# A change to a kernel

A Trainium2 kernel in raw Bass. Each change is traced through the code before it is run; then its result is given, and at the end why.

## The inputs

From the reference program:

~~~python
kernel_name = 'mk_sandwich_d1_jaxref_r4_5beb32'
_drawn_inputs = setup_inputs
def setup_inputs(seed: int=0):
    np.random.seed(seed)
    _w = jnp.asarray
    def _L0_attn_setup():
        import jax, jax.numpy as jnp
        import numpy as np
        B, S, D = (2, 512, 256)
        H, P = (16, 64)
        NUM_OUT = 256
        key = jax.random.key(seed)
        ks = jax.random.split(key, 9)
        sc = 0.05
        return {'x': jax.random.normal(ks[0], (B, S, D), jnp.float32), 'q_w': jax.random.normal(ks[1], (H, P, D), jnp.float32) * sc, 'q_b': jax.random.normal(ks[2], (H, 1, P), jnp.float32) * sc, 'k_w': jax.random.normal(ks[3], (H, P, D), jnp.float32) * sc, 'k_b': jax.random.normal(ks[4], (H, 1, P), jnp.float32) * sc, 'v_w': jax.random.normal(ks[5], (H, P, D), jnp.float32) * sc, 'v_b': jax.random.normal(ks[6], (H, 1, P), jnp.float32) * sc, 'l_w': jax.random.normal(ks[7], (NUM_OUT, P * H), jnp.float32) * sc, 'l_b': jax.random.normal(ks[8], (1, NUM_OUT), jnp.float32) * sc}
    _L0_attn_in = _L0_attn_setup()
    def _L0_ffn_setup():
        import jax, jax.numpy as jnp
        import numpy as np
        DIM = 256
        def _reference_tuple_inner(x, W_r, W_k, W_v, mu_r, mu_k):
            B, T, C = x.shape
            x_prev = jnp.concatenate([jnp.zeros((B, 1, C), x.dtype), x[:, :-1, :]], axis=1)
            xr = mu_r * x + (1.0 - mu_r) * x_prev
            xk = mu_k * x + (1.0 - mu_k) * x_prev
            r = jax.nn.sigmoid(jnp.einsum('btc,dc->btd', xr, W_r))
            k = jnp.einsum('btc,dc->btd', xk, W_k)
            k_act = jnp.square(jax.nn.relu(k))
            out = r * jnp.einsum('btc,dc->btd', k_act, W_v)
            new_state = x[:, -1, :]
            return (out, new_state)
        key = jax.random.key(seed)
        ks = jax.random.split(key, 6)
        B, T, C = (8, 512, DIM)
        x = jax.random.normal(ks[0], (B, T, C), dtype=jnp.float32)
        s = 1.0 / np.sqrt(C)
        W_r = jax.random.uniform(ks[1], (C, C), jnp.float32, -s, s)
        W_k = jax.random.uniform(ks[2], (C, C), jnp.float32, -s, s)
        W_v = jax.random.uniform(ks[3], (C, C), jnp.float32, -s, s)
        mu_r = jax.random.uniform(ks[4], (C,), jnp.float32)
        mu_k = jax.random.uniform(ks[5], (C,), jnp.float32)
        return {'x': x, 'W_r': W_r, 'W_k': W_k, 'W_v': W_v, 'mu_r': mu_r, 'mu_k': mu_k}
    _L0_ffn_in = _L0_ffn_setup()
    _d = {'L0_attn_x': _L0_attn_in['x'], 'L0_attn_q_w': _L0_attn_in['q_w'], 'L0_attn_q_b': _L0_attn_in['q_b'], 'L0_attn_k_w': _L0_attn_in['k_w'], 'L0_attn_k_b': _L0_attn_in['k_b'], 'L0_attn_v_w': _L0_attn_in['v_w'], 'L0_attn_v_b': _L0_attn_in['v_b'], 'L0_attn_l_w': _L0_attn_in['l_w'], 'L0_attn_l_b': _L0_attn_in['l_b'], 'L0_ffn_W_r': _L0_ffn_in['W_r'], 'L0_ffn_W_k': _L0_ffn_in['W_k'], 'L0_ffn_W_v': _L0_ffn_in['W_v'], 'L0_ffn_mu_r': _L0_ffn_in['mu_r'], 'L0_ffn_mu_k': _L0_ffn_in['mu_k']}
    _x0 = _d['L0_attn_x']
    _d['L0_attn_x'] = jax.random.normal(jax.random.fold_in(jax.random.key(seed), 1), (8, 1024, 256), dtype=_x0.dtype)
    del _x0
    return _d
def setup_inputs(seed=0):
    import zlib
    import numpy as np
    out = dict(_drawn_inputs(seed))
    spreads = {}
    factors = {}
    for name, (base, spread) in spreads.items():
        noise = np.random.default_rng([zlib.crc32(name.encode()), seed]).standard_normal(out[name].shape)
        drawn = base * np.exp(spread * noise) if base else spread * noise
        out[name] = jnp.asarray(drawn.astype(out[name].dtype))
    for name, factor in factors.items():
        out[name] = (out[name] * factor).astype(out[name].dtype)
    return out
~~~

## The kernel

This version passes the check below. Parts that the changes do not touch are left out, as marked.

~~~python
from contextlib import ExitStack
import concourse.bass as bass
from concourse import mybir
F32 = mybir.dt.float32
F32R = mybir.dt.float32r
ALU = mybir.AluOpType
ACT = mybir.ActivationFunctionType
AX = mybir.AxisListType
P = 128
HALF = 512
EPS = 1e-5
def attention_ffn_block(nc, x, wqk, bqk, wv, vb, wl, lb, ffn, mu, out, v_scr, c_scr):
    tokens, D = x.shape
    PAIRS = wqk.shape[0] - 1
    HP = PAIRS * P
    Dh = P // 2
    S = 1024
    B = tokens // S
    KT = S // P
    DC = D // P
    SLOTS = B * PAIRS
    assert PAIRS == 8 and KT == 8 and DC == 2 and S == 2 * HALF and B >= 3
    x_tiles = x.rearrange("(n p) d -> n p d", p=P)
# ... lines 24 to 26 left out
    with ExitStack() as ctx:
        def sb(name, shape, dt=F32):
            return ctx.enter_context(nc.sbuf_tensor(name, shape, dt))
        def sem(name):
            return ctx.enter_context(nc.semaphore(name))
# ... lines 32 to 35 left out
        q_st = sb("q_st", [P, 2, 2, S], F32R)
        k_st = sb("k_st", [P, 2, 2, S], F32R)
        k_sw = sb("k_sw", [P, 2, 2, S], F32R)
        e_ring = sb("e_ring", [P, 4, S])
        qk_f = sb("qk_f", [P, 2, HALF])
# ... lines 41 to 46 left out
        c_in = sb("c_in", [P, PAIRS, P])
        c_hi, c_lo = sb("c_hi", [P, PAIRS, P], F32R), sb("c_lo", [P, PAIRS, P], F32R)
# ... lines 49 to 52 left out
        att = sb("att", [P, D])
        x1 = sb("x1", [P, 2, D])
        y_t = sb("y_t", [P, DC, P + 1])
        mix = sb("mix", [P, 2, DC, P])
        mix_hi, mix_lo = sb("mix_hi", [P, 2, DC, P], F32R), sb("mix_lo", [P, 2, DC, P], F32R)
        k_sq = sb("k_sq", [P, DC, P])
        ka_hi, ka_lo = sb("ka_hi", [P, DC, P], F32R), sb("ka_lo", [P, DC, P], F32R)
        gate, ff = sb("gate", [P, D]), sb("ff", [P, D])
        l_bias = sb("l_bias", [P, D])
# ... lines 62 to 68 stand in the diff
        stats = sb("stats", [P, 4, 6])
        mean_var = sb("mean_var", [P, 4, 2])
# ... lines 71 to 75 left out
        score = [ctx.enter_context(nc.psum_tensor(f"score{h}", [P, S], F32)) for h in range(2)]
        context = ctx.enter_context(nc.psum_tensor("context", [P, S], F32))
        side = [ctx.enter_context(nc.psum_tensor(f"side{j}", [P, HALF], F32)) for j in range(2)]
        def sems(names):
            return [sem(n) for n in names.split()]
        bias_dma, wv_dma, wl_dma, ffn_dma, pool_ready, wv_high, wv_split, weights_high, weights_split = sems(
# ... lines 82 to 84 left out
        first_v_dma = sems("first_v_dma0 first_v_dma1")
        first_moments, first_power, first_norm, first_t, first_high, first_low, first_v, first_out = sems(
            "first_moments first_power first_norm first_t first_high first_low first_v first_out")
        scores_done, context_done, xn_transposed, v_done, qk_done = sems(
# ... lines 89 to 98 stand in the diff
        x_in_dma, w_raw_dma, x_res_dma, c_in_dma, v_pair_dma, v_out_dma, q_dma = sems(
            "x_in_dma w_raw_dma x_res_dma c_in_dma v_pair_dma v_out_dma q_dma")
# ... lines 101 to 107 stand in the diff
        AHEAD = {
            "pe": ((context_done, 2), (xn_transposed, 1), (v_done, 2), (qk_done, 4), (att_done, 1),
                   (y_transposed, 1), (ffr_done, 1), (ffv_done, 1)),
            "dve": ((in_step, len(IN)), (post_step, len(POST)), (mix_step, len(MIX)), (tail_step, 2 * len(TAIL))),
# ... lines 112 to 115 left out
        sp_passed, pool_passed, act_passed, dve_passed = sems("sp_passed pool_passed act_passed dve_passed")
        def exp_at(i, kt, h):
            return i * 16 + (kt * 2 + h + 3)
        def context_at(i, kt):
            return i * 8 + (kt + 3)
        def in_at(i, step):
            return i * len(IN) + (IN.index(step) + 1 + len(IN))
        def post_at(n, step):
            return n * len(POST) + (POST.index(step) + 1 + len(POST))
        def mix_at(n, step):
            return n * len(MIX) + (MIX.index(step) + 1 + len(MIX))
        def tail_at(n, step):
            return n * len(TAIL) + (TAIL.index(step) + 1 + 2 * len(TAIL))
        def ff_at(n, step):
            return n * len(FF) + (FF.index(step) + 1)
# ... lines 131 to 136 stand in the diff
        def qk_at(n, u):
            return n * 4 + (u + 5)
# ... lines 139 to 144 left out
        def walk(fori, first_tiles, slot, last_slot):
# ... lines 146 to 158 left out
            first = SLOTS - 8
            with fori(0, 3) as q:
                for par in range(2):
# ... lines 162 to 171 stand in the diff
            return slice(h * Dh, (h + 1) * Dh)
        raw = e_ring[:, :, :].rearrange("p a c -> p (a c)")
        raw_wl = raw[:, 0:2 * S].rearrange("p (g d) -> p g d", d=D)
        raw_ffn = raw[:, 2 * S:2 * S + 3 * DC * D].rearrange("p (w c) -> p w c", w=3)
        raw_x = raw[:, 2 * S:4 * S].rearrange("p (t d) -> p t d", d=D)
        def first_tile(t):
# ... lines 178 to 183 stand in the diff
            for s, n in AHEAD["sp"]:
                sp.sem_inc(s, n)
# ... lines 186 to 215 left out
            def move_k(n, par, c):
                sp.wait_ge(lo_done, lo_at(n, 2 + c))
                sp.sem_inc(sp_passed, 1)
                for dst, src in ((k_st, k_sw), (k_sw, k_st)):
                    sp.dma_start(dst[Dh:P, par, 0, halves(c)].bitcast(F32),
                                 src[0:Dh, par, 0, halves(c)].bitcast(F32)).then_inc(k_dma[c], 16)
                    sp.dma_start(dst[0:Dh, par, 1, halves(c)].bitcast(F32),
                                 src[Dh:P, par, 1, halves(c)].bitcast(F32)).then_inc(k_dma[c], 16)
            def load_post(n, par, stored):
                sp.wait_ge(tail_step, tail_at(n - 2, "out"))
                sp.sem_inc(sp_passed, 1)
                sp.dma_start(x1[:, par, :], x_tiles[n]).then_inc(x_res_dma, 16)
                sp.wait_ge(c_lo_done, n + 1)
                sp.sem_inc(sp_passed, 1)
                sp.wait_ge(c_out_dma, stored)
                sp.sem_inc(sp_passed, 1)
                sp.dma_start(c_in[:, :, :], c_scr_tiles[n]).then_inc(c_in_dma, 16)
            def first_tiles():
                load_w(0, 0)
                sp.wait_ge(wv_split, 1)
                sp.dma_start(e_ring[:, 0:2, :], wl).then_inc(wl_dma, 16)
                for t in range(KT):
                    sp.wait_ge(first_out, 2 * t + 2)
# ... lines 239 to 247 left out
                move_k(0, 0, 0)
            def slot(s):
                if s.pre:
# ... lines 251 to 259 stand in the diff
                    sp.sem_inc(sp_passed, 1)
                if s.more:
                    load_v(s.i + 1, 1 - s.par)
# ... lines 263 to 271 stand in the diff
            sp.wait_ge(c_out_dma, 16 * (SLOTS + 1))
        @block.gpsimd
        def _(pool):
# ... lines 275 to 278 left out
            pool.memset(not_first[:, :], 1.0)
            pool.memset(ident[:, :], 0.0).then_inc(pool_ready, 1)
# ... lines 281 to 287 stand in the diff
            def power(row, sem_, at, done, n):
                pool.wait_ge(sem_, at)
                pool.sem_inc(pool_passed, 1)
                pool.tensor_tensor(var_eps[:, row:row + 1], mean_var[:, row, 1:2], eps[:, :], ALU.add).then_inc(done, 1)
# ... lines 292 to 295 left out
            def split_w(n):
                pool.wait_ge(w_hi_done, n + 1)
                pool.sem_inc(pool_passed, 1)
                pool.wait_ge(qk_done, qk_at(n - 1, 3))
# ... lines 300 to 309 stand in the diff
                    pool.sem_inc(pool_passed, 1)
                for h, done in enumerate((lo_first, lo_done)):
                    rows = head_rows(h)
# ... lines 313 to 320 left out
            def scale_v(s, kt):
                pool.wait_ge(inv_done, s.i * 8 + (kt + 1))
                pool.sem_inc(pool_passed, 1)
                if kt == 0:
                    pool.wait_ge(v_pair_dma, s.i * 16 + 16)
                    pool.sem_inc(pool_passed, 1)
                pool.tensor_tensor(v_scaled[:, kt % 2, :].rearrange("p (h c) -> p h c", h=2),
                                   v_pair[:, s.par, kt, :].rearrange("p (h c) -> p h c", h=2),
# ... lines 329 to 335 stand in the diff
                low(c_lo[:, :, :], c_in[:, :, :], c_hi[:, :, :]).then_inc(c_lo_done, 1)
            def split_ka(n):
                pool.wait_ge(tail_step, tail_at(n, "high"))
                pool.sem_inc(pool_passed, 1)
                low(ka_lo[:, :, :], k_sq[:, :, :], ka_hi[:, :, :]).then_inc(ka_lo_done, 1)
            def split_mix(n):
                pool.wait_ge(mix_step, mix_at(n, "high"))
                pool.sem_inc(pool_passed, 1)
                low(mix_lo[:, :, :, :], mix[:, :, :, :], mix_hi[:, :, :, :]).then_inc(mix_lo_done, 1)
            def first_tiles():
                for g in range(2):
# ... lines 347 to 351 left out
                    pool.wait_ge(first_power, 2 * g + 1)
# ... lines 353 to 359 stand in the diff
            def power_att(n):
                power(LN_ATT, post_step, post_at(n, "mean"), rstd_att, n)
            def power_x1(n):
                power(LN_X1, post_step, post_at(n, "x1_mean"), rstd_x1, n)
            def power_ff(n):
                power(LN_FF, tail_step, tail_at(n, "mean"), rstd_ff, n)
            def slot(s):
# ... lines 367 to 405 stand in the diff
            for s, n in AHEAD["act"]:
                act.sem_inc(s, n)
            act.wait_ge(bias_dma, 64)
            act.activation(qk_bias[:, 0, :], qk_bias[:, 0, :], ACT.Copy, scale=Dh ** -0.5).then_inc(bias_ready, 1)
            act.wait_ge(bias_ready, 1)
            def high_w(n):
                act.wait_ge(w_raw_dma, n * 16 + 16)
                act.wait_ge(qk_done, qk_at(n - 1, 3))
                act.activation(w_hi[:, :, :], w_raw[:, :, :], ACT.Copy).then_inc(w_hi_done, 1)
            def keep_xt(i, buf, t):
                act.wait_ge(in_step, in_at(i, "low"))
                act.sem_inc(act_passed, 1)
                for dst, src in ((xt_hi, xn_hi), (xt_lo, xn_lo)):
                    last = act.activation(dst[:, buf, :, bass.ts(t, P)], src[:, :, :].bitcast(F32), ACT.Copy)
                last.then_inc(xt_done, 1)
            def full_qk(n, pair, u):
                act.wait_ge(qk_done, qk_at(n, u))
                act.wait_ge(lo_done, lo_at(n, u - 2))
                act.sem_inc(act_passed, 1)
# ... lines 425 to 435 stand in the diff
                    act.wait_ge(context_done, i * 8 + (kt + 1))
# ... lines 437 to 461 stand in the diff
                act.wait_ge(c_out_dma, i * 16 + 16)
                act.activation(c_out[:, :], context[:, :], ACT.Copy).then_inc(c_out_done, 1)
            def store_context(i, b, p):
                act.wait_ge(c_out_done, i + 2)
# ... lines 466 to 470 left out
            def first_tiles():
# ... lines 472 to 474 left out
                for t in range(KT):
                    act.wait_ge(first_t, t + 1)
                    act.activation(xt_hi[:, 0, :, bass.ts(t, P)],
                                   score[t % 2][:, 0:D].rearrange("p (c t) -> p c t", c=DC),
                                   ACT.Copy).then_inc(first_high, 1)
                act.wait_ge(wl_dma, 16)
                act.activation(wl_hi[:, :, :], raw_wl, ACT.Copy).then_inc(weights_high, 1)
# ... lines 482 to 491 stand in the diff
                exps(0, 0)
# ... lines 493 to 529 stand in the diff
        @block.vector
        def _(dve):
            for s, n in AHEAD["dve"]:
                dve.sem_inc(s, n)
            dve.memset(y_t[:, :, :], 0.0)
            def high(out, full):
                return dve.tensor_copy(out, full)
# ... lines 537 to 554 left out
            def in_split(i):
# ... lines 556 to 561 left out
                low(xn_lo[:, :, :], xn, xn_hi[:, :, :]).then_inc(in_step, 1)
            def in_v(i, c):
                dve.wait_ge(v_done, v_at(i, c))
                if c == 0:
# ... lines 566 to 576 stand in the diff
                    dve.reduce_max(neg_max[:, kt % 2, h:h + 1], score[h][:, :], AX.X,
                                   negate=True).then_inc(max_done, 1)
            def inverse(i, kt):
                dve.wait_ge(exp_done, exp_at(i, kt, 1))
                dve.reciprocal(e_inv[:, kt % 2, :], e_sum[:, kt % 2, :]).then_inc(inv_done, 1)
# ... lines 582 to 588 stand in the diff
                dve.tensor_tensor(att[:, :], side[0][:, 0:D], l_bias[:, :], ALU.add).then_inc(post_step, 1)
                moments(LN_ATT, att[:, :], post_step, post_at(n, "bias"), post_at(n, "stats"))
            def post_residual(n, par):
                dve.wait_ge(rstd_att, n * 2 + 2)
                normalise(att[:, :], att[:, :], LN_ATT).then_inc(post_step, 1)
                dve.wait_ge(x_res_dma, n * 16 + 16)
                dve.wait_ge(post_step, post_at(n, "norm"))
                dve.tensor_tensor(x1[:, par, :], att[:, :], x1[:, par, :], ALU.add).then_inc(post_step, 1)
                moments(LN_X1, x1[:, par, :], post_step, post_at(n, "x1"), post_at(n, "x1_stats"))
            def post_y(n, par):
                dve.wait_ge(rstd_x1, n * 2 + 2)
                normalise(att[:, :], x1[:, par, :], LN_X1).then_inc(post_step, 1)
            def post_mix(n):
                dve.wait_ge(y_step, y_at(n, 2))
                dve.wait_ge(ffr_done, n + 1)
                dve.tensor_tensor(mix[:, 1, :, :], y_t[:, :, 1:P + 1], y_t[:, :, 0:P],
                                  ALU.subtract).then_inc(mix_step, 1)
                dve.wait_ge(mix_step, mix_at(n, "diff"))
                for w in range(2):
                    for c in range(DC):
                        last = dve.scalar_tensor_tensor(mix[:, w, c, :], mix[:, 1, c, :], mu_sb[:, w, c:c + 1],
                                                        y_t[:, c, 0:P], ALU.mult, ALU.add)
                last.then_inc(mix_step, 1)
                dve.wait_ge(mix_step, mix_at(n, "mix"))
                high(mix_hi[:, :, :, :], mix[:, :, :, :]).then_inc(mix_step, 1)
            def tail_square(n):
                dve.wait_ge(ff_step, ff_at(n, "relu"))
                dve.tensor_tensor(k_sq[:, :, :], k_sq[:, :, :], k_sq[:, :, :], ALU.mult).then_inc(tail_step, 1)
                dve.wait_ge(tail_step, tail_at(n, "square"))
                dve.wait_ge(ffv_done, n + 1)
                high(ka_hi[:, :, :], k_sq[:, :, :]).then_inc(tail_step, 1)
# ... lines 620 to 630 stand in the diff
                normalise(ff[:, :], ff[:, :], LN_FF).then_inc(tail_step, 1)
                dve.wait_ge(tail_step, tail_at(n, "norm"))
                dve.tensor_tensor(ff[:, :], ff[:, :], x1[:, par, :], ALU.add).then_inc(tail_step, 1)
            def first_tiles():
# ... lines 635 to 655 left out
                for t in range(KT):
# ... lines 657 to 660 left out
                    for c in range(2):
                        dve.wait_ge(first_v, 2 * t + c + 1)
                        dve.tensor_tensor((v_out, c_out)[t % 2][:, halves(c)], first_bank(t, c),
                                          v_bias[:, halves(c)], ALU.add).then_inc(first_out, 1)
                dve.wait_ge(weights_high, 2)
# ... lines 666 to 690 stand in the diff
                        maxima(s.i, kt + 1)
                    elif s.more:
                        maxima(s.i + 1, 0)
# ... lines 694 to 728 stand in the diff
        @block.tensor
# ... lines 730 to 739 stand in the diff
                         for t in ((a_hi, b_hi), (a_hi, b_lo), (a_lo, b_hi))]
                for k, (a, b) in enumerate(terms):
                    mm = pe.matmul(out, a, b, start=first and k == 0, stop=last and k == len(terms) - 1)
                return mm
            def transpose_xn(i):
                take(0, (in_step, in_at(i, "low")))
                pe.wait_ge(in_step, in_at(i, "norm"))
                for c in range(DC):
                    mm = pe.transpose(side[0][:, bass.ts(c, P)], x_n[:, bass.ts(c, P)], ident[:, :])
# ... lines 749 to 755 left out
            def project_qk(n, u):
                take(1, (f_done, f_at(n, u)))
                if u == 0:
                    pe.wait_ge(w_lo_done, n + 2)
                    pe.wait_ge(xt_done, (n // 8) * 8 + 1)
                w = slice((u // 2) * P, (u // 2) * P + P)
                buf = (n // 8) % 2
                split_product(side[1][:, :],
                              [(w_hi[:, k, w], w_lo[:, k, w], xt_hi[:, buf, k, halves(u % 2)],
                                xt_lo[:, buf, k, halves(u % 2)]) for k in range(DC)]).then_inc(qk_done, 1)
# ... lines 766 to 778 left out
            def weighted(i, kt):
# ... lines 780 to 782 left out
                for c in range(2):
                    for h in range(2):
                        mm = pe.matmul(context[head_rows(h), halves(c)], v_scaled[:, kt % 2, head_rows(h)],
                                       e_ring[:, (2 * kt + h) % 4, halves(c)], start=kt == 0, stop=kt == KT - 1)
# ... lines 787 to 823 stand in the diff
                pe.wait_ge(pool_ready, 2)
                def first_transpose(t):
                    pe.wait_ge(first_norm, KT + t + 1)
                    if t >= 2:
                        pe.wait_ge(first_low, t - 1)
                    for c in range(DC):
                        mm = pe.transpose(score[t % 2][:, bass.ts(c, P)], first_tile(t)[:, bass.ts(c, P)], ident[:, :])
# ... lines 831 to 834 left out
                for t in range(KT):
                    pe.wait_ge(first_low, t + 1)
                    for c in range(2):
                        if t >= 2:
                            pe.wait_ge(first_out, 2 * (t - 2) + c + 1)
                        split_product(first_bank(t, c),
                                      [(xt_hi[:, 0, k, bass.ts(t, P)], xt_lo[:, 0, k, bass.ts(t, P)],
                                        wv_hi[:, k, halves(c)], wv_lo[:, k, halves(c)])
# ... lines 843 to 895 stand in the diff
    import concourse.bacc as bacc
# ... lines 897 to 899 left out
    B, S, D = x.shape
    H, Dh, _ = f["attn_q_w"].shape
# ... lines 902 to 928 left out
~~~

## The check

Each version is built for the chip and then run in the instruction-level simulator with its race detector on. The run must end, and the outputs must be finite and agree with the reference within bounds. A version can fail by a data race, a semaphore race, a deadlock, NaN or inf, wrong values, a read of memory that it has not written, or a refusal by the build. The simulator fills memory that was never written with NaN and refuses most reads of bytes that still belong to an earlier tile. The race detector takes semaphore waits and drains, with what follows from them, as order. Queue order serves between TensorE's matmuls and transposes, except in the row-tile case below; on another engine it does not order a compute instruction's write after an earlier compute instruction's read, whatever the distance. It also counts as data races, when nothing orders them, two engines on one PSUM bank and 32-partition quadrant, reads included; two matmuls from different row tiles of one tiling mode into one bank and quadrant; and two Pool instructions in which different Q7 cores both read or both write the same 16 partitions, the cores being counted from each operand's start partition. A wait on an engine's compute instruction covers its earlier compute instructions. Most reads of SBUF or PSUM bytes last written under another tensor's name are refused, padding included.

## Change 1, to the kernel above

~~~diff
--- before.py
+++ after.py
@@ -62,7 +62,7 @@
         ident = sb("ident", [P, P])
         qk_bias = sb("qk_bias", [P, 2, PAIRS + 1])
         mu_sb = sb("mu_sb", [P, 2, DC])
-        not_first = sb("not_first", [P, KT])
+        not_first = sb("not_first", [P, KT + 1])
         neg_half = sb("neg_half", [P, 1])
         neg_max = sb("neg_max", [P, 2, 2])
         e_sum, e_inv = sb("e_sum", [P, 2, 2]), sb("e_inv", [P, 2, 2])
@@ -89,10 +89,10 @@
             "scores_done context_done xn_transposed v_done qk_done")
         att_done, y_transposed, ffk_done, ffr_done, ffv_done = sems(
             "att_done y_transposed ffk_done ffr_done ffv_done")
-        max_done, inv_done, in_step, q_hi_done, post_step, mix_step, tail_step = sems(
-            "max_done inv_done in_step q_hi_done post_step mix_step tail_step")
-        exp_done, f_done, k_hi_done, w_hi_done, xt_done, y_step, ff_step, c_out_done = sems(
-            "exp_done f_done k_hi_done w_hi_done xt_done y_step ff_step c_out_done")
+        max_done, inv_done, in_step, c_hi_done, post_step, mix_step, tail_step = sems(
+            "max_done inv_done in_step c_hi_done post_step mix_step tail_step")
+        exp_done, f_done, hi_done, w_hi_done, xt_done, y_step, ff_step, c_out_done = sems(
+            "exp_done f_done hi_done w_hi_done xt_done y_step ff_step c_out_done")
         v_scaled_done, lo_first, lo_done, w_lo_done, c_lo_done, ka_lo_done, mix_lo_done = sems(
             "v_scaled_done lo_first lo_done w_lo_done c_lo_done ka_lo_done mix_lo_done")
         rstd_in, rstd_att, rstd_x1, rstd_ff = sems("rstd_in rstd_att rstd_x1 rstd_ff")
@@ -101,7 +101,7 @@
         k_dma = sems("k_dma0 k_dma1")
         c_out_dma, out_dma = sems("c_out_dma out_dma")
         IN = "stats mean norm high low v0 v1".split()
-        POST = "high bias stats mean norm x1 x1_stats x1_mean y".split()
+        POST = "bias stats mean norm x1 x1_stats x1_mean y".split()
         MIX = "diff mix high".split()
         TAIL = "square high gate product stats mean norm out".split()
         FF = "relu exp sum".split()
@@ -131,6 +131,8 @@
         def y_at(n, step):
             return n * 2 + step
         def f_at(n, u):
+            return n * 4 + (u + 1)
+        def hi_at(n, u):
             return n * 4 + (u + 1)
         def lo_at(n, u):
             return n * 4 + (u + 3)
@@ -162,10 +164,13 @@
                     slot(Slot(q * 2 + (first + par), B - 1, q * 2 + par, par, pre=False))
             slot(Slot(first + 6, B - 1, 6, 0, pre=False))
             slot(Slot(first + 7, B - 1, 7, 1, pre=False, qk=False, more=False))
-            with fori(0, KT // 2) as q:
+            last_slot(first, first - 1, None, 1)
+            with fori(0, 3) as q:
                 for par in range(2):
-                    last_slot(q * 2 + (first + par), q * 2 + (first + par - 1), par)
-            last_slot(None, SLOTS - 1, 0)
+                    last_slot(q * 2 + (first + 1 + par), q * 2 + (first + par), q * 2 + (first - 1 + par), par)
+            last_slot(first + 7, first + 6, first + 5, 0)
+            last_slot(None, SLOTS - 1, SLOTS - 2, 1)
+            last_slot(None, None, SLOTS - 1, 0)
         def halves(c):
             return slice(c * HALF, (c + 1) * HALF)
         def head_rows(h):
@@ -178,6 +183,9 @@
             return raw_x[:, t, :]
         def first_bank(t, c):
             return side[1 - c][:, :] if t % 2 else context[:, halves(c)]
+        SIDE0, SIDE1, LAST_K, LAST_R, LAST_Y = range(5)
+        banks = [side[0][:, :], side[1][:, :], context[:, 0:HALF], context[:, HALF:S], score[0][:, 0:HALF]]
+        OUT_PARTS = ((0, 2), (2, 5), (5, 8))
         block = ctx.enter_context(nc.Block())
         @block.sync
         def _(sp):
@@ -251,9 +259,9 @@
                     load_x(s.i)
                 if s.qk:
                     load_w(s.i + 1, s.p + 1)
-                move_k(s.i, s.par, 1)
                 if s.post:
                     load_post(s.i - 8, s.par, s.b * 128 + 16)
+                move_k(s.i, s.par, 1)
                 if s.pre:
                     store_v(s.i, s.b + 1, s.p)
                     sp.wait_ge(v_out_dma, s.i * 16 + 32)
@@ -263,9 +271,9 @@
                 if s.qk:
                     move_q(s.i + 1, 1 - s.par)
                     move_k(s.i + 1, 1 - s.par, 0)
-            def last_slot(n, o, par):
+            def last_slot(n, a, o, par):
                 if n is not None:
-                    load_post(n, par, 16 * SLOTS + 16)
+                    load_post(n, 1 - par, 16 * SLOTS + 16)
             walk(sp.Fori, first_tiles, slot, last_slot)
             sp.wait_ge(out_dma, 16 * (SLOTS + 1))
             sp.wait_ge(v_out_dma, 16 * (SLOTS - 7))
@@ -281,7 +289,7 @@
             pool.wait_ge(pool_ready, 1)
             pool.affine_select(out=ident[:, :], in_=ident[:, :], compare_op=ALU.not_equal, fill=1.0, base=0,
                                pattern=[[-1, P]], channel_multiplier=1)
-            pool.memset(not_first[:, 0:1], 0.0).then_inc(pool_ready, 1)
+            pool.memset(not_first[:, 1:2], 0.0).then_inc(pool_ready, 1)
             pool.wait_ge(pool_ready, 2)
             def low(out, full, high):
                 return pool.tensor_tensor(out, full, high.bitcast(F32), ALU.subtract)
@@ -300,10 +308,7 @@
                 pool.sem_inc(pool_passed, 1)
                 low(w_lo[:, :, :], w_raw[:, :, :], w_hi[:, :, :]).then_inc(w_lo_done, 1)
             def split_qk(n, par, u):
-                if u < 2:
-                    pool.wait_ge(q_hi_done, n * 2 + (u + 1))
-                else:
-                    pool.wait_ge(k_hi_done, n * 2 + (u - 1))
+                pool.wait_ge(hi_done, hi_at(n, u))
                 pool.sem_inc(pool_passed, 1)
                 if u == 0:
                     pool.wait_ge(q_dma, n * 32 + 32)
@@ -329,7 +334,7 @@
                                    e_inv[:, kt % 2, :].unsqueeze(2).broadcast_to([P, 2, Dh]),
                                    ALU.mult).then_inc(v_scaled_done, 1)
             def split_context(n):
-                pool.wait_ge(post_step, post_at(n, "high"))
+                pool.wait_ge(c_hi_done, n + 1)
                 pool.sem_inc(pool_passed, 1)
                 pool.wait_ge(att_done, n + 1)
                 pool.sem_inc(pool_passed, 1)
@@ -353,7 +358,7 @@
                     pool.tensor_tensor(first_rstd[:, tiles], first_eps[:, tiles], neg_half[:, :].broadcast_to([P, 4]),
                                        ALU.pow).then_inc(first_power, 1)
                 split_w(0)
-                for u in range(4):
+                for u in range(3):
                     split_qk(0, 0, u)
             def power_in(i):
                 power(LN_IN, in_step, in_at(i, "mean"), rstd_in, i)
@@ -367,39 +372,39 @@
                 n, o = s.i - 8, s.i - 9
                 for kt in range(KT):
                     scale_v(s, kt)
+                    if kt == 0 and s.tail:
+                        power_att(o)
                     if kt == 0 and s.pre:
                         power_in(s.i)
                     if kt == 0 and s.tail:
-                        split_mix(o)
+                        power_x1(o)
+                    if kt == 1:
+                        split_qk(s.i, s.par, 3)
                     if kt == 1 and s.qk:
                         split_w(s.i + 1)
-                    if kt == 2 and s.tail:
-                        split_ka(o)
                     if kt == 2 and s.post:
                         split_context(n)
-                    if kt == 5 and s.post:
-                        power_att(n)
+                    if kt == 3 and s.tail:
+                        split_mix(o)
+                    if kt == 5 and s.tail:
+                        split_ka(o)
                     if 3 <= kt <= 5 and s.qk:
                         split_qk(s.i + 1, 1 - s.par, kt - 3)
-                    if kt == 5 and s.post:
-                        power_x1(n)
                     if kt == 6 and s.tail:
                         power_ff(o)
-                    if kt == 7 and s.qk:
-                        split_qk(s.i + 1, 1 - s.par, 3)
-            def last_slot(n, o, par):
+            def last_slot(n, a, o, par):
+                if a is not None:
+                    power_att(a)
+                if o is not None:
+                    split_ka(o)
+                if a is not None:
+                    power_x1(a)
                 if n is not None:
                     split_context(n)
                 if o is not None:
-                    split_mix(o)
-                if n is not None:
-                    power_att(n)
-                if o is not None:
-                    split_ka(o)
-                if n is not None:
-                    power_x1(n)
-                if o is not None:
                     power_ff(o)
+                if a is not None:
+                    split_mix(a)
             walk(pool.Fori, first_tiles, slot, last_slot)
         @block.scalar
         def _(act):
@@ -425,11 +430,12 @@
                 act.activation(qk_f[:, u % 2, :], side[1][:, :], ACT.Identity,
                                bias=qk_bias[:, u // 2, bass.ds(pair, 1)],
                                scale=Dh ** -0.5 if u < 2 else 1.0).then_inc(f_done, 1)
-            def high_k(n, par, c):
-                act.wait_ge(f_done, f_at(n, 2 + c))
+            def high_qk(n, par, u):
+                act.wait_ge(f_done, f_at(n, u))
                 for h in range(2):
-                    last = act.activation(k_st[head_rows(h), par, h, halves(c)], qk_f[head_rows(h), c, :], ACT.Copy)
-                last.then_inc(k_hi_done, 1)
+                    last = act.activation((q_st, k_st)[u // 2][head_rows(h), par, h, halves(u % 2)],
+                                          qk_f[head_rows(h), u % 2, :], ACT.Copy)
+                last.then_inc(hi_done, 1)
             def exps(i, kt):
                 for h in range(2):
                     act.wait_ge(max_done, i * 16 + (kt * 2 + h + 1))
@@ -437,25 +443,25 @@
                     act.activation(e_ring[:, (2 * kt + h) % 4, :], score[h][:, :], ACT.Exp,
                                    bias=neg_max[:, kt % 2, h:h + 1],
                                    accum_out=e_sum[:, kt % 2, h:h + 1]).then_inc(exp_done, 1)
-            def ff_relu(n):
+            def ff_relu(n, bank):
                 act.wait_ge(ffk_done, n + 1)
                 act.wait_ge(ka_lo_done, n + 1)
-                act.activation(k_sq[:, :, :], side[1][:, 0:D].rearrange("p (c t) -> p c t", c=DC),
+                act.activation(k_sq[:, :, :], banks[bank][:, 0:D].rearrange("p (c t) -> p c t", c=DC),
                                ACT.Relu).then_inc(ff_step, 1)
-            def ff_gate(n):
+            def ff_gate(n, bank):
                 act.wait_ge(ffr_done, n + 2)
                 act.wait_ge(tail_step, tail_at(n - 1, "product"))
-                act.activation(gate[:, :], side[0][:, 0:D], ACT.Exp, scale=-1.0).then_inc(ff_step, 1)
+                act.activation(gate[:, :], banks[bank][:, 0:D], ACT.Exp, scale=-1.0).then_inc(ff_step, 1)
                 act.wait_ge(ff_step, ff_at(n, "exp"))
                 act.activation(gate[:, :], gate[:, :], ACT.Copy, bias=1.0).then_inc(ff_step, 1)
-            def keep_y(n, t):
+            def keep_y(n, t, bank):
                 act.wait_ge(mix_step, mix_at(n - 1, "mix"))
                 act.sem_inc(act_passed, 1)
                 act.activation(y_t[:, :, 0:1], y_t[:, :, P:P + 1], ACT.Copy,
                                scale=not_first[:, bass.ds(t, 1)]).then_inc(y_step, 1)
                 act.wait_ge(y_transposed, n + 2)
                 act.wait_ge(y_step, y_at(n, 1))
-                act.activation(y_t[:, :, 1:P + 1], side[1][:, 0:D].rearrange("p (c t) -> p c t", c=DC),
+                act.activation(y_t[:, :, 1:P + 1], banks[bank][:, 0:D].rearrange("p (c t) -> p c t", c=DC),
                                ACT.Copy).then_inc(y_step, 1)
             def keep_context(i):
                 act.wait_ge(context_done, context_at(i, 7))
@@ -482,10 +488,9 @@
                 act.wait_ge(ffn_dma, 16)
                 act.activation(ffn_hi[:, :, :, :].rearrange("p w c d -> p w (c d)"), raw_ffn,
                                ACT.Copy).then_inc(weights_high, 1)
-                for u in range(4):
+                for u in range(3):
                     full_qk(0, 0, u)
-                    if u >= 2:
-                        high_k(0, 0, u - 2)
+                    high_qk(0, 0, u)
                 act.wait_ge(weights_split, 1)
                 for d in first_v_dma:
                     act.wait_ge(d, 16 * KT // 2)
@@ -493,37 +498,36 @@
             def slot(s):
                 n, o = s.i - 8, s.i - 9
                 for kt in range(KT):
-                    if kt == 0 and s.qk:
-                        high_w(s.i + 1)
+                    if kt == 1:
+                        full_qk(s.i, s.p, 3)
+                        high_qk(s.i, s.par, 3)
                     if kt == 2 and s.tail:
-                        ff_gate(o)
-                    if kt == 2 and s.pre:
-                        keep_xt(s.i, (s.b + 1) % 2, s.p)
+                        keep_y(o, s.p, SIDE0)
+                    if kt == 4 and s.tail:
+                        ff_relu(o, SIDE0)
+                    if kt == 5 and s.tail:
+                        ff_gate(o, SIDE0)
                     if 3 <= kt <= 5 and s.qk:
                         full_qk(s.i + 1, s.p + 1, kt - 3)
-                    if kt == 5 and s.qk:
-                        high_k(s.i + 1, 1 - s.par, 0)
-                    if kt == 7 and s.qk:
-                        full_qk(s.i + 1, s.p + 1, 3)
-                        high_k(s.i + 1, 1 - s.par, 1)
-                    if kt == 7 and s.post:
-                        keep_y(n, s.p)
+                        high_qk(s.i + 1, 1 - s.par, kt - 3)
                     if kt < KT - 1:
                         exps(s.i, kt + 1)
                     elif s.more:
                         exps(s.i + 1, 0)
-                    if kt == 1 and s.tail:
-                        ff_relu(o)
+                    if kt == 1 and s.pre:
+                        keep_xt(s.i, (s.b + 1) % 2, s.p)
+                    if kt == 1 and s.qk:
+                        high_w(s.i + 1)
                 keep_context(s.i)
                 store_context(s.i, s.b, s.p)
                 if s.tail:
                     store_out(o)
-            def last_slot(n, o, par):
+            def last_slot(n, a, o, par):
                 if o is not None:
-                    ff_relu(o)
-                    ff_gate(o)
-                if n is not None:
-                    keep_y(n, n - (SLOTS - 8))
+                    ff_relu(o, LAST_K)
+                    ff_gate(o, LAST_R)
+                if a is not None:
+                    keep_y(a, a - (SLOTS - 9), LAST_Y)
                 if o is not None:
                     store_out(o)
             walk(act.Fori, first_tiles, slot, last_slot)
@@ -566,11 +570,6 @@
                     dve.wait_ge(v_out_dma, i * 16 + 16)
                 dve.tensor_tensor(v_out[:, halves(c)], side[1 - c][:, :], v_bias[:, halves(c)],
                                   ALU.add).then_inc(in_step, 1)
-            def high_q(n, par, u):
-                dve.wait_ge(f_done, f_at(n, u))
-                for h in range(2):
-                    last = high(q_st[head_rows(h), par, h, halves(u)], qk_f[head_rows(h), u, :])
-                last.then_inc(q_hi_done, 1)
             def maxima(i, kt):
                 for h in range(2):
                     dve.wait_ge(scores_done, i * 16 + (kt * 2 + h + 1))
@@ -582,7 +581,7 @@
             def post_high_context(n):
                 dve.wait_ge(c_in_dma, n * 16 + 16)
                 dve.wait_ge(att_done, n + 1)
-                high(c_hi[:, :, :], c_in[:, :, :]).then_inc(post_step, 1)
+                high(c_hi[:, :, :], c_in[:, :, :]).then_inc(c_hi_done, 1)
             def post_attention(n):
                 dve.wait_ge(att_done, n + 2)
                 dve.wait_ge(y_transposed, n + 1)
@@ -620,11 +619,11 @@
             def tail_gate(n):
                 dve.wait_ge(ff_step, ff_at(n, "sum"))
                 dve.reciprocal(gate[:, :], gate[:, :]).then_inc(tail_step, 1)
-            def tail_product(n):
+            def tail_product(n, bank):
                 dve.wait_ge(ffv_done, n + 2)
                 dve.wait_ge(out_dma, n * 16 + 16)
                 dve.wait_ge(tail_step, tail_at(n, "gate"))
-                dve.tensor_tensor(ff[:, :], side[0][:, 0:D], gate[:, :], ALU.mult).then_inc(tail_step, 1)
+                dve.tensor_tensor(ff[:, :], banks[bank][:, 0:D], gate[:, :], ALU.mult).then_inc(tail_step, 1)
                 moments(LN_FF, ff[:, :], tail_step, tail_at(n, "product"), tail_at(n, "stats"))
             def tail_out(n, par):
                 dve.wait_ge(rstd_ff, n * 2 + 2)
@@ -666,25 +665,27 @@
                 low(wl_lo[:, :, :], raw_wl, wl_hi[:, :, :])
                 low(ffn_lo[:, :, :, :].rearrange("p w c d -> p w (c d)"), raw_ffn,
                     ffn_hi[:, :, :, :].rearrange("p w c d -> p w (c d)")).then_inc(weights_split, 1)
-                for u in range(2):
-                    high_q(0, 0, u)
                 maxima(0, 0)
             def slot(s):
                 n, o = s.i - 8, s.i - 9
                 for kt in range(KT):
                     inverse(s.i, kt)
+                    if kt == 0 and s.tail:
+                        post_attention(o)
                     if kt == 0 and s.pre:
                         in_moments(s.i)
                     if kt == 1 and s.pre:
                         in_split(s.i)
+                    if kt == 1 and s.tail:
+                        post_y(o, 1 - s.par)
                     if kt == 2 and s.pre:
                         in_v(s.i, 0)
+                    if kt == 2 and s.post:
+                        post_high_context(n)
                     if kt == 3 and s.pre:
                         in_v(s.i, 1)
-                    if kt == 5 and s.post:
-                        post_attention(n)
-                    if kt == 6 and s.post:
-                        post_y(n, s.par)
+                    if kt == 6 and s.tail:
+                        tail_product(o, SIDE1)
                     if kt == 7 and s.tail:
                         tail_out(o, 1 - s.par)
                     if kt < KT - 1:
@@ -694,35 +695,30 @@
                     if kt == 0 and s.pre:
                         in_norm(s.i)
                     if kt == 0 and s.tail:
+                        post_residual(o, 1 - s.par)
+                    if kt == 2 and s.tail:
                         post_mix(o)
-                    if kt == 1 and s.tail:
+                    if kt == 4 and s.tail:
                         tail_square(o)
-                    if kt == 2 and s.post:
-                        post_high_context(n)
-                    if kt == 3 and s.tail:
+                    if kt == 5 and s.tail:
                         tail_gate(o)
-                    if 3 <= kt <= 4 and s.qk:
-                        high_q(s.i + 1, 1 - s.par, kt - 3)
-                    if kt == 5 and s.post:
-                        post_residual(n, s.par)
-                    if kt == 6 and s.tail:
-                        tail_product(o)
-            def last_slot(n, o, par):
+            def last_slot(n, a, o, par):
+                if a is not None:
+                    post_attention(a)
+                if o is not None:
+                    tail_square(o)
+                if a is not None:
+                    post_residual(a, par)
                 if n is not None:
                     post_high_context(n)
                 if o is not None:
-                    post_mix(o)
-                if n is not None:
-                    post_attention(n)
+                    tail_gate(o)
+                if a is not None:
+                    post_y(a, par)
                 if o is not None:
-                    tail_square(o)
-                    tail_gate(o)
-                if n is not None:
-                    post_residual(n, par)
-                if o is not None:
-                    tail_product(o)
-                if n is not None:
-                    post_y(n, par)
+                    tail_product(o, SIDE1)
+                if a is not None:
+                    post_mix(a)
                 if o is not None:
                     tail_out(o, 1 - par)
             walk(dve.Fori, first_tiles, slot, last_slot)
@@ -730,10 +726,10 @@
         def _(pe):
             for s, n in AHEAD["pe"]:
                 pe.sem_inc(s, n)
-            busy = [[], []]
+            busy = [[] for _ in banks]
             def take(bank, *freed):
-                for s, at in busy[bank]:
-                    pe.wait_ge(s, at)
+                for done, at in busy[bank]:
+                    pe.wait_ge(done, at)
                 busy[bank] = list(freed)
             def split_product(out, pairs, first=True, last=True):
                 terms = [t for a_hi, a_lo, b_hi, b_lo in pairs
@@ -787,37 +783,36 @@
                 mm.then_inc(context_done, 1)
             def project_out(n, part):
                 if part == 0:
-                    take(0, (post_step, post_at(n, "bias")))
+                    take(SIDE0, (post_step, post_at(n, "bias")))
                     pe.wait_ge(c_lo_done, n + 2)
                 mm = split_product(side[0][:, 0:D],
                                    [(c_hi[:, g, :], c_lo[:, g, :], wl_hi[:, g, :], wl_lo[:, g, :])
-                                    for g in range(part * PAIRS // 2, (part + 1) * PAIRS // 2)],
-                                   first=part == 0, last=part == 1)
-                if part == 1:
+                                    for g in range(*OUT_PARTS[part])], first=part == 0, last=part == 2)
+                if part == 2:
                     mm.then_inc(att_done, 1)
-            def transpose_y(n):
-                take(1, (y_step, y_at(n, 2)))
+            def transpose_y(n, bank):
+                take(bank, (y_step, y_at(n, 2)))
                 pe.wait_ge(post_step, post_at(n, "y"))
                 for c in range(DC):
-                    mm = pe.transpose(side[1][:, bass.ts(c, P)], att[:, bass.ts(c, P)], ident[:, :])
+                    mm = pe.transpose(banks[bank][:, bass.ts(c, P)], att[:, bass.ts(c, P)], ident[:, :])
                 mm.then_inc(y_transposed, 1)
-            def feed_k(n):
-                take(1, (ff_step, ff_at(n, "relu")))
+            def feed_k(n, bank):
+                take(bank, (ff_step, ff_at(n, "relu")))
                 pe.wait_ge(mix_lo_done, n + 1)
                 for d in range(DC):
-                    mm = split_product(side[1][:, bass.ts(d, P)],
+                    mm = split_product(banks[bank][:, bass.ts(d, P)],
                                        [(ffn_hi[:, 1, c, bass.ts(d, P)], ffn_lo[:, 1, c, bass.ts(d, P)],
                                          mix_hi[:, 1, c, :], mix_lo[:, 1, c, :]) for c in range(DC)])
                 mm.then_inc(ffk_done, 1)
-            def feed_r(n):
-                take(0, (ff_step, ff_at(n, "exp")))
-                split_product(side[0][:, 0:D],
+            def feed_r(n, bank):
+                take(bank, (ff_step, ff_at(n, "exp")))
+                split_product(banks[bank][:, 0:D],
                               [(mix_hi[:, 0, c, :], mix_lo[:, 0, c, :], ffn_hi[:, 0, c, :], ffn_lo[:, 0, c, :])
                                for c in range(DC)]).then_inc(ffr_done, 1)
-            def feed_v(n):
-                take(0, (tail_step, tail_at(n, "product")))
+            def feed_v(n, bank):
+                take(bank, (tail_step, tail_at(n, "product")))
                 pe.wait_ge(ka_lo_done, n + 2)
-                split_product(side[0][:, 0:D],
+                split_product(banks[bank][:, 0:D],
                               [(ka_hi[:, c, :], ka_lo[:, c, :], ffn_hi[:, 2, c, :], ffn_lo[:, 2, c, :])
                                for c in range(DC)]).then_inc(ffv_done, 1)
             def first_tiles():
@@ -843,53 +838,56 @@
                                        for k in range(DC)]).then_inc(first_v, 1)
                     if t + 2 < KT:
                         first_transpose(t + 2)
-                busy[:] = [[], [(first_out, 2 * KT)]]
-                for u in range(4):
+                busy[SIDE1] = [(first_out, 2 * KT)]
+                for u in range(3):
                     project_qk(0, u)
                 pe.wait_ge(first_out, 2 * KT)
                 scores(0, 0, 0)
             def slot(s):
                 n, o = s.i - 8, s.i - 9
-                busy[0] = ([(tail_step, tail_at(o - 1, "product")), (post_step, post_at(n - 1, "bias"))] if s.tail
-                           else [(in_step, in_at(s.i - 1, "v1"))])
-                busy[1] = [(y_step, y_at(n - 1, 2))] if s.tail else [(f_done, f_at(s.i, 3))]
-                if s.tail:
-                    busy[1].append((f_done, f_at(s.i, 3)))
+                busy[SIDE0] = [(post_step, post_at(o, "bias")) if s.tail else (in_step, in_at(s.i - 1, "v1"))]
+                busy[SIDE1] = [(tail_step, tail_at(o - 1, "product")), (f_done, f_at(s.i, 2))][not s.tail:]
                 for kt in range(KT):
                     if kt < KT - 1:
                         scores(s.i, s.par, kt + 1)
                     elif s.more:
                         scores(s.i + 1, 1 - s.par, 0)
                     weighted(s.i, kt)
+                    if kt == 0:
+                        project_qk(s.i, 3)
                     if kt == 0 and s.pre:
                         transpose_xn(s.i)
-                    if kt == 1 and s.tail:
-                        feed_k(o)
-                        feed_r(o)
                     if kt == 1 and s.pre:
                         project_v(s.i, 0)
+                    if kt == 1 and s.tail:
+                        transpose_y(o, SIDE0)
                     if kt == 2 and s.pre:
                         project_v(s.i, 1)
                     if 2 <= kt <= 4 and s.qk:
                         project_qk(s.i + 1, kt - 2)
-                    if 3 <= kt <= 4 and s.post:
-                        project_out(n, kt - 3)
+                    if kt == 3 and s.tail:
+                        feed_k(o, SIDE0)
+                    if kt == 4 and s.tail:
+                        feed_r(o, SIDE0)
                     if kt == 5 and s.tail:
-                        feed_v(o)
-                    if kt == 6 and s.qk:
-                        project_qk(s.i + 1, 3)
-                    if kt == 6 and s.post:
-                        transpose_y(n)
-            def last_slot(n, o, par):
-                busy[:] = [[(tail_step, tail_at(o - 1, "product"))], [(y_step, y_at(o, 2))]]
+                        feed_v(o, SIDE1)
+                    if kt >= 5 and s.post:
+                        project_out(n, kt - 5)
+            def last_slot(n, a, o, par):
+                if o is not None:
+                    busy[SIDE1] = [(tail_step, tail_at(o - 1, "product"))]
+                    busy[LAST_K] = [(ff_step, ff_at(o - 1, "relu")), (c_out_done, SLOTS + 1)]
+                    busy[LAST_R] = [(ff_step, ff_at(o - 1, "exp")), (c_out_done, SLOTS + 1)]
+                    feed_k(o, LAST_K)
+                    feed_r(o, LAST_R)
+                    feed_v(o, SIDE1)
+                if a is not None:
+                    busy[LAST_Y] = [(y_step, y_at(a - 1, 2)), (exp_done, exp_at(SLOTS - 1, KT - 1, 1))]
+                    transpose_y(a, LAST_Y)
                 if n is not None:
-                    project_out(n, 0)
-                    project_out(n, 1)
-                feed_k(o)
-                feed_r(o)
-                feed_v(o)
-                if n is not None:
-                    transpose_y(n)
+                    busy[SIDE0] = [(post_step, post_at(a, "bias"))]
+                    for part in range(3):
+                        project_out(n, part)
             walk(pe.Fori, first_tiles, slot, last_slot)
 def kernel(**inputs):
     import numpy as np
~~~

### Trace

1. Hunks, in order.
- `not_first` gains a column.
- Semaphores: `q_hi_done` and `k_hi_done` become `hi_done`, and `c_hi_done` replaces the `high` step of `POST`.
- `hi_at` is added.
- `walk` gets a three-tile last phase (n, a, o).
- `banks` and `OUT_PARTS` are added.
- SP: `load_post` now comes before `move_k`, and `last_slot` loads with `1 - par`.
- Pool: the zero moves to `not_first` column 1; `split_qk` u=3 moves to kt 1 of its own slot; `power_att`, `power_x1`, `split_mix` and `split_ka` are reordered for o.
- ACT: `high_qk` makes all high parts; `ff_relu`, `ff_gate` and `keep_y` take a bank; the kt positions move.
- DVE: `high_q` goes; `post_attention`, `post_residual`, `post_y` move from n in slot n+8 to o in slot o+9.
- PE: `busy` has five banks; `project_qk(s.i, 3)` sits at kt 0; `project_out` is in three parts.

2. `not_first`. In a slot, `keep_y(o, s.p, SIDE0)` has o = i-9, so s.p = 1 means position 0 of the sequence. Column 1 is 0.0, the others 1.0. At s.p = 0 the tile is position 7 and column 0 holds 1.0. In the last phase a-(SLOTS-9) runs 0 to 8, and a = SLOTS-8 gives 1. Index 8 fits `KT + 1`. The two memsets are separated by `pool.wait_ge(pool_ready, 1)`.

3. Semaphore arithmetic. `hi_at(n,u)` is n*4+u+1. `first_tiles` does u = 0..2, slot 0 does `high_qk(0,..,3)` at kt 1, then tile 1 u 0..2 at kt 3..5. The count follows the order. `POST` has 8 entries; AHEAD and `post_at` both use `len(POST)`. `c_hi_done` starts at 0 and `split_context` waits n+1, which is right.

4. `walk` ends. Slot SLOTS-1 projects n = SLOTS-9 and finishes o = SLOTS-10. Then come (first, first-1, None), the loop with n = first+1..first+6, (first+7, first+6, first+5), (None, SLOTS-1, SLOTS-2), (None, None, SLOTS-1). Each tile is visited once per stage. Parity: first is even, the first call has par = 1, so n loads into x1[:, 0] and a = first-1 reads x1[:, 1]. The others alternate likewise.

5. Is the `xt` buffer still read when it is rewritten? `project_qk(8b-1, 3)` now runs in slot 8b-1 and `keep_xt` writes that buffer in slot 8b at kt 1. ACT has by then done `full_qk(8b-1, ..., 3)`, behind `act.wait_ge(qk_done, qk_at(n, u))`. For w, `high_w` and `split_w` still wait `qk_at(n - 1, 3)`. Both reads are closed off.

6. Does the tail chain in one slot cycle? `post_attention` DVE kt 0; `power_att` Pool kt 0; `post_residual` DVE kt 0; `power_x1` Pool kt 0; `post_y` DVE kt 1; `transpose_y` PE kt 1; `keep_y` ACT kt 2; `post_mix` DVE kt 2; `split_mix` Pool kt 3; `feed_k` PE kt 3; `ff_relu` ACT kt 4; `tail_square` DVE kt 4; `split_ka` Pool kt 5; `feed_v` PE kt 5; `tail_product` DVE kt 6; `power_ff` Pool kt 6; `tail_out` DVE kt 7. At kt 5 PE's `project_out` part 0 takes SIDE0 after `(ff_step, exp)`, made by `ff_gate` on ACT at kt 5 before `exps(s.i, 6)`, from `feed_r` at PE kt 4. No cycle appears in the printed lines.

7. SIDE1 in a slot: `project_qk(i,3)` waits product(o-1) and f(i,2); without `s.pre`, `project_qk(i+1,0)` at kt 2 then waits f(i,3), issued by ACT at kt 1, and with it `project_v(i,0)` uses the bank in between. `feed_v` follows u = 2, and the next slot restores both entries. SIDE0 passes from xn to y, v1, k, r and `project_out`; the body of `project_v` is left out. In the last phase LAST_K and LAST_R wait `(c_out_done, SLOTS + 1)`, the final context copy if `c_out_done` starts one ahead, as `store_context`'s wait for i + 2 suggests. LAST_Y waits the final exp of head 1, which covers head 0's before it on ACT.

8. `x1` and its load. SP: `sp.wait_ge(tail_step, tail_at(n - 2, "out"))`, then a DMA `.then_inc(x_res_dma, 16)`. Are the bytes safe? `tail_at(n-2,"out")` = (n-2)*8+24, the last read of x1 by tile n-2, in the same buffer. The data is ordered.

9. Is the count safe too? The consumer is `dve.wait_ge(x_res_dma, n * 16 + 16)` in `post_residual(n)`. Before the change, that ran in slot n+8 at kt 5, and `tail_out(n-1)` came after it at kt 7 of the same slot. `load_post(n+1)` waits for `tail_at(n-1, "out")`, so DVE had already passed the wait for DMA n when DMA n+1 was issued.
After the change, `post_residual(n)` runs in slot n+9 at kt 0, while `tail_out(n-1)` still runs in slot n+8 at kt 7. `load_post(n+1)` still waits only for the latter. The release now precedes the consumer's wait instead of following it.

10. By numbers. Slot 8: `load_post(0)` waits tail_step >= 8, met by the 16 ahead, and starts DMA 0 into x1[:, 0], sem 0 to 16. Slot 9: `load_post(1)` waits tail_step >= 16, also met by the ahead, and starts DMA 1 into x1[:, 1], sem 16 to 32. DVE waits x_res_dma >= 16 in slot 9, kt 0, in `post_residual(0)`. Middle, n = 20: `load_post(21)` waits 176, `tail_out(19)` in slot 28; `post_residual(20)` waits 336 in slot 29. Neither `load_post` waits on `x_res_dma` itself.

11. Could another SP wait between the two loads close it? After DMA n, SP waits `c_lo_done` n+1, which is `split_context(n-1)` if c_lo_done is one ahead (project_out's n + 2 suggests it), then `c_out_dma`, `lo_done` in `move_k`, `v_out_dma`, and the semaphores of `store_v`, `load_v`, `load_x`, `load_w`, `move_q`. Some of those bodies are left out, but the only printed wait on `x_res_dma` is in `post_residual`, and it is later. `c_in_dma` is a different transfer. No printed SP wait names `x_res_dma` before DMA n+1's issue.

12. Does the shared SP queue order them? By the Trainium skill's DMA page, completion is not FIFO per issuing engine, the 16 SDMA engines finish independently, and two in-flight DMAs sharing a semaphore let an intermediate wait pass on the later one's increments. If DMA n+1 is issued while DMA n is in flight, its increments can meet the wait for n*16+16 while part of x1[:, par] is stale. The last phase repeats it: `load_post(n, 1 - par)` waits `tail_out(n-2)`, while `post_residual(n-1)` comes later in that step.

13. Other counts. `c_in_dma`: c_in(n+1) waits `c_lo_done` n+2, which would be `split_context(n)`, behind `c_hi_done` n+1, behind DVE's c_in_dma wait; ordered. `out_dma` is waited in `tail_product` before ff is reused, with `store_out` after `tail_out`; one outstanding. The sole weakened count is x_res_dma.

14. Weighing. Values, parities, banks and the kt chain hold in the printed lines. The likely fault is a wait on `x_res_dma` which increments of two DMAs can meet if nothing orders them, first at slot 9. It is structural, on the order of waits and not on timing. Being about the count, it would be met as a semaphore race before any stale x1 value shows. The remaining doubt is a line giving the order.

Verdict before the run: it fails with a semaphore race (chance of passing: 9 in 100).

### Result

The version deadlocked.

~~~text
DeadlockException: Deadlock detected!
simulate(): machine quiescent with 9 timeline(s) still parked — deadlock:
  Core 0: DVE waits for SP, SP waits for DVE.
  The program has branches, so an instruction said to be still to come may never run.
  Core 0: DVE is stuck at I-7574 (EventSemaphore, just before kernel.py:540): c_in_dma (Sem161) is 912 and must be >= 928. SP I-996 (DMACopy, kernel.py:240) would add 16, but comes 7 instructions after I-978, where SP is stuck; 2 more instructions would add to it.
  Core 0: SP is stuck at I-978 (EventSemaphore, just before kernel.py:235): tail_step (Sem138) is 458 and must be >= 464. DVE I-7537 (TensorTensor, kernel.py:615) adds 1 on each pass of its loop, and DVE is stuck in that loop at I-7574; 39 more instructions would add to it.
  Core 0: PE is stuck at I-11751 (Matmult, kernel.py:797): post_step (Sem136) is 463 and must be >= 464. DVE I-7516 (TensorTensor, kernel.py:588) adds 1 on each pass of its loop, and DVE is stuck in that loop at I-7574; 31 more instructions would add to it.
  Core 0: PL is stuck at I-2823 (EventSemaphore, just before kernel.py:295): c_hi_done (Sem135) is 57 and must be >= 58. DVE I-7575 (TensorCopy, kernel.py:540) would add 1, but comes 1 instruction after I-7574, where DVE is stuck; 2 more instructions would add to it.
  Core 0: ACT is stuck at I-12279 (FusedRegOps, just before kernel.py:464): y_transposed (Sem128) is 57 and must be >= 58. PE I-11752 (Mat
~~~

## Trying a fix

With SLOTS = 64, DVE stops in `post_high_context(57)`: `c_in_dma` is 912, and 57*16+16 = 928 is needed. SP stops in `load_post(57)` before issuing that copy: `tail_at(55, "out")` = 464, `tail_step` is 458. The new `last_slot` puts `post_high_context(n)` before `tail_out(n - 2)` in one step, while `load_post` asks for `tail_out(n - 2)` before both copies. Only the `x1` copy needs it, so `c_in` can go first; moving DVE's call would also delay `split_context`. The parked PE, Pool and ACT waits follow from DVE; ACT's entry is cut off. Steps 9 to 12 suspect another gap at the same place: that nothing printed orders consecutive `x_res_dma` increments. A wait for n*16 on SP before the next `x1` copy supplies that order.

~~~diff
--- before.py
+++ after.py
@@ -231,7 +231,4 @@
                                  src[Dh:P, par, 1, halves(c)].bitcast(F32)).then_inc(k_dma[c], 16)
             def load_post(n, par, stored):
-                sp.wait_ge(tail_step, tail_at(n - 2, "out"))
-                sp.sem_inc(sp_passed, 1)
-                sp.dma_start(x1[:, par, :], x_tiles[n]).then_inc(x_res_dma, 16)
                 sp.wait_ge(c_lo_done, n + 1)
                 sp.sem_inc(sp_passed, 1)
@@ -239,4 +236,9 @@
                 sp.sem_inc(sp_passed, 1)
                 sp.dma_start(c_in[:, :, :], c_scr_tiles[n]).then_inc(c_in_dma, 16)
+                sp.wait_ge(tail_step, tail_at(n - 2, "out"))
+                sp.sem_inc(sp_passed, 1)
+                sp.wait_ge(x_res_dma, n * 16)
+                sp.sem_inc(sp_passed, 1)
+                sp.dma_start(x1[:, par, :], x_tiles[n]).then_inc(x_res_dma, 16)
             def first_tiles():
                 load_w(0, 0)
~~~

`c_in` 57 now waits only for `split_context(56)` and the context stores, all earlier, so DVE reaches `tail_out(55)` and releases the `x1` copy. `post_residual(57)` comes one step later. The wait for n*16 counts exactly the earlier copies and is 0 for n = 0. The rest of the last phase shows no cycle in printed lines. The remaining risk is a race that the deadlock hid, perhaps resting on left-out lines. Chance of passing: 77 in 100.

The patched version passed the check.

The run confirms that the new order in `load_post` ends the deadlock; the patched version was not run on a chip. The patch cures it, and `x1` copies now queue behind the `c_in` waits. The `x_res_dma` wait was not tested alone. "Nothing printed orders" is false for the last phase's loop: `post_residual(a)` precedes `tail_out(o)`. `c_in` 57 does not wait "only" for those: copy 56 of `x1` is queued before it. Naming `split_context(56)` guesses at a left-out `AHEAD` entry.

## Why change 1 failed

Each engine takes its waits in program order, so a DMA cannot be issued past an earlier wait on its queue, even one that it does not need; the rule comes from code and message. The old phase had o = n - 1, so `tail_out(n - 2)` belonged to the call before. In slots it ends one slot earlier too. A chip would hang the same way, since both waits are unsatisfiable.

The trace in hindsight. Step 6 went wrong by scope: it looked for a cycle only through one slot and never ran the new `last_slot` with numbers. Step 4 listed the loop from n = first+1, for which the diff gives o = first-1, and step 8 had `tail_at(n-2,"out")`; together they put SP's release inside the same call. Step 13 called `c_in_dma` ordered from its count alone, without asking whether the DMA can be issued.

Step 12 is false for the loop of the last phase: there `load_post(n)` waits for `tail_out(n-2)`, which DVE reaches only after `post_residual(n-1)`.

The `x_res_dma` suspicion of steps 9 to 11 does not stand for the slots of the failing version, which passed slot 9 with no semaphore race: a later copy on SP's queue over the same 16 SDMA engines, such as `c_in`'s, lands each engine's increment after that engine's earlier writes, and DVE waits for the full count of `c_in`'s copy before a step that SP waits for ahead of the next `x1` copy. The patched version also has SP's wait for n*16, which puts each `x1` increment after those that the earlier waits count. Step 14 named only the kt chain, which is that of the slots, and was wrong that a semaphore race would be met: the run ended in the deadlock, in the last phase and long after slot 9.

To carry over. When a software-pipelined epilogue gains a stage, run its first full call with numbers on every engine, and check that no DMA queued behind a wait for a consumer's step is needed by that consumer before that step; here the step was `tail_out(n - 2)`.
